# A change to a kernel

A Trainium2 kernel in raw Bass. Each change is traced through the code before it is run; then its result is given, and at the end why.

## The inputs

From the reference program:

~~~python
kernel_name = 'mk_adaln_attn_ffn_d1_seqx_r8_9083c5'
~~~

The reference program's inputs, by name, type and shape:

~~~text
x: float32 [64, 32, 128]
cond_1024: float32 [64, 128]
mask_Bx1x1xS_ff0: float32 [64, 1, 1, 32]
L0_cond_c_attn_w: float32 [128, 384]
L0_cond_c_attn_b: float32 [384]
L0_cond_c_proj_w: float32 [128, 128]
L0_cond_c_proj_b: float32 [128]
L0_cond_uk_w: float32 [128, 128]
L0_cond_uk_b: float32 [128]
L0_cond_uv_w: float32 [128, 128]
L0_cond_uv_b: float32 [128]
L0_attn_q_proj_w: float32 [128, 128]
L0_attn_k_proj_w: float32 [128, 128]
L0_attn_v_proj_w: float32 [128, 128]
L0_attn_b_proj_w: float32 [4, 128]
L0_attn_q_conv_w: float32 [128, 4]
L0_attn_k_conv_w: float32 [128, 4]
L0_attn_v_conv_w: float32 [128, 4]
L0_attn_fir_short_w: float32 [4, 32, 7]
L0_attn_fir_long_w: float32 [4, 32, 31]
L0_attn_alpha: float32 [4, 1]
L0_attn_gmix_w1: float32 [256, 128]
L0_attn_gmix_b1: float32 [256]
L0_attn_gmix_w2: float32 [16, 256]
L0_attn_gmix_b2: float32 [16]
L0_attn_o_norm_w: float32 [32]
L0_attn_o_proj_w: float32 [128, 128]
L0_cond2_WQ_w: float32 [128, 1024]
L0_cond2_WQ_b: float32 [1024]
L0_cond2_WK_w: float32 [128, 1024]
L0_cond2_WK_b: float32 [1024]
L0_cond2_WV_w: float32 [128, 1024]
L0_cond2_WV_b: float32 [1024]
L0_cond2_WO_w: float32 [1024, 128]
L0_cond2_WO_b: float32 [128]
L0_ffn_router_w: float32 [8, 128]
L0_ffn_router_b: float32 [8]
L0_ffn_fc1_w: float32 [8, 512, 128]
L0_ffn_fc1_b: float32 [8, 512]
L0_ffn_fc2_w: float32 [8, 128, 512]
L0_ffn_fc2_b: float32 [8, 128]
L0_ffn_layer_scale: float32 [8, 128]
~~~

## The kernel

This version passes the check below. Parts that the changes do not touch are left out, as marked.

~~~python
import numpy as np
import concourse.bass as bass
from concourse import mybir
from contextlib import ExitStack
NB, L, D = 64, 32, 128
N = NB * L
P = 128
T = N // P
J = P // L
CH = 4
NC = N // CH
H1, D1 = 16, 8
# ... lines 13 to 16 left out
C3 = H3 * D3 // P
K3 = L + 2
E, HID = 8, 512
HC = HID // P
CAP = int(1.2 * (N // E + 1))
SLOTS = E * CAP
TH, NH = T // 2, N // 2
AREA_A = 15200
AREA = AREA_A + 19744
XROWS = SLOTS + 2 * N
SP = -(-SLOTS // P)
YROWS = 3 * N + SLOTS
PADW = L + 3
NEG = -1e30
# ... lines 31 to 37 stand in the diff
           ("bpT", H2), ("gw1T", 2 * D), ("gw2T", 2 * H1), ("opT", D), ("wq3", C3 * P), ("wk3", C3 * P),
           ("wv3", C3 * P), ("wo3", C3 * P), ("rwT", E),
           ("cwq", 4), ("cwk", 4), ("cwv", 4),
           ("firs", 7), ("firl", 31), ("gb1", 2), ("onw", 1), ("bq3", C3), ("bk3", C3), ("bv3", C3), ("bo3", 1),
           ("fb1", E * HC), ("fb2", E), ("lsc", E),
           ("gb2r", H1), ("alphar", 4), ("rbr", E)]
def offsets(fields):
    at, out = 0, {}
    for name, width in fields:
        out[name] = (at, width)
        at += width
    return out, at
def program(nc, xT, w, cst, mask, fc1, fc2, xscr, yscr, nscr, vscr, uscr, zscr, out):
    fp32, i32 = mybir.dt.float32, mybir.dt.int32
    ALU, ACT, AX = mybir.AluOpType, mybir.ActivationFunctionType, mybir.AxisListType
# ... lines 53 to 55 left out
    with ctx:
# ... lines 57 to 62 left out
        XT = sb("XT", N)
        hT = sb("hT", N)
# ... lines 65 to 71 left out
        PS = ctx.enter_context(nc.psum_tensor("PS", [P, 8, 512], fp32))
# ... lines 73 to 75 left out
        def cs(name, a=0, b=None):
            o, n = co[name]
            return Cn[:, o + a:o + (n if b is None else b)]
# ... lines 79 to 81 left out
        def small(n):
            a = small_at[0]
            small_at[0] += n
            return SM[:, a:a + n]
        ident = cs("ident")
        def br(at, n):
            return AR[:, AREA_A + at:AREA_A + at + n]
        def bank(i, cols=512, at=0):
            return PS[:, i, at:at + cols]
# ... lines 91 to 105 left out
        mx1 = small(2 * H1).rearrange("p (r h) -> p r h", r=2)
        sm1 = small(H1)
        rs1 = small(H1)
# ... lines 109 to 131 left out
        beta, nk, nq, cf1, cf2 = (small(TH * H2).rearrange("p (h t) -> p h t", h=H2) for _ in range(5))
        gate, mu, sd, bmx = (small(TH * 16).rearrange("p (t r h) -> p t r h", t=TH, r=4) for _ in range(4))
        lmx, oms = (small(TH * 4).rearrange("p (t h) -> p t h", t=TH) for _ in range(2))
# ... lines 135 to 141 left out
        PTc = ar(6848, 512)
        PTd = ar(7360, 1024).rearrange("p (h i q) -> p h i q", h=H3, i=2)
        aT3 = ar(8384, 1024).rearrange("p (c n) -> p c n", c=C3)
        Pie3 = ar(9408, 64).rearrange("p (j h) -> p j h", j=J)
        PiT3 = AR[0:64, 9472:9600]
        YT = ar(9600, 128)
        EZ = ar(12304, SP * (D + 1)).rearrange("p (a c) -> p a c", a=SP)
        Y = ar(10240, T * (D + 1)).rearrange("p (t c) -> p t c", t=T)
        FW = br(0, 8192).rearrange("p (e s n) -> p e s n", e=E, s=2)
        mx3, sm3, rs3 = small(H3), small(H3), small(H3)
        LG = small(T * E).rearrange("p (t e) -> p t e", t=T)
        lm = small(T)
        OH = small(2 * T * E).rearrange("p (s t e) -> p s t e", s=2, t=T)
        tq = small(T * E).rearrange("p (t e) -> p t e", t=T)
# ... lines 156 to 164 stand in the diff
        XGT = ar(776, 2 * CAP).rearrange("p (r n) -> p r n", r=2)
        GH = ar(776 + 2 * CAP, 2 * HC * CAP).rearrange("p (r m n) -> p r m n", r=2, m=HC)
        YE = ar(776 + 10 * CAP, 2 * CAP).rearrange("p (r n) -> p r n", r=2)
        YO = ar(776 + 12 * CAP, 768).rearrange("p (r s c) -> p r s c", r=2, s=3)
# ... lines 169 to 174 stand in the diff
        s_img, s_imgsb = sem("img_ps"), sem("img_sb")
        s_qp, s_kp, s_qsw, s_ksw = sem("q_ps"), sem("k_ps"), sem("q_swz"), sem("k_swz")
        s_zero, s_k00 = sem("zeroed"), sem("k_img_slot")
        s_vie, s_z1p, s_z1 = sem("vie"), sem("z1_ps"), sem("z1_sb")
        s_ak, s_ak3, s_z2p, s_z2s, s_z2d, s_z2 = sem("ak_ps"), sem("ak_sb"), sem("z2_ps"), sem("z2_sb"), sem("z2_dram"), sem("z2_in")
        s_mk = sem("mask_sum")
        a_kx, a_s, a_s1, a_mx, a_s3, a_p, a_pn, a_xr = (sem(f"a_{n}") for n in ("kx", "s", "s1", "mx", "s3", "p", "pn", "xr"))
        a_pie, a_t, a_pt, a_v, a_vt, a_vx, a_pv, a_at, a_h, a_hs = (
            sem(f"a_{n}") for n in ("pie", "t", "pt", "v", "vt", "vx", "pv", "at", "h", "hs"))
        ch_v, ch_a = sem("dve_chain"), sem("act_chain")
        b_full, b_free = [sem(f"b_full{i}") for i in range(2)], [sem(f"b_free{i}") for i in range(2)]
        (b_pad, b_cv, b_silu, b_qm, b_qa, b_sq, b_coef, b_vb, b_gsc, b_vd, b_u0, b_nd, b_pn, b_solved, b_ud,
         b_fm, b_fa, b_fl, b_st, b_dev, b_dd, b_ddsq, b_dsq, b_std, b_stds, b_ee, b_exp, b_wts, b_mixp, b_mix, b_osq, b_ors, b_on,
         b_utm) = (sem(f"b_{n}") for n in (
             "pad cv silu qm qa sq coef vb gsc vd u0 nd pn solved ud fm fa fl st dev dd ddsq dsq std stds ee exp wts "
             "mixp mix osq ors on utm").split())
        (c_q, c_qs, c_k, c_ks, c_kx, c_t, c_ts, c_s, c_s1, c_mx, c_s3, c_p, c_pn, c_ptc, c_pie, c_ptd, c_pit, c_pits, c_pv, c_at,
         c_y, c_ys, c_yt, c_ytm, c_lg, c_zero) = (sem(f"c_{n}") for n in (
             "q qs k ks kx t ts s s1 mx s3 p pn ptc pie ptd pit pits pv at y ys yt ytm lg zero").split())
        (d_ex, d_exps, d_oh, d_cum, d_slot, d_sc, d_xt, d_xts, d_f1, d_f1s, d_f2, d_ye, d_yt, d_yts, d_x1t, d_x1s, d_out, d_fin,
         d_xz, d_fw, d_zt, d_yz, d_di) = (sem(f"d_{n}") for n in (
             "ex exps oh cum slot sc xt xts f1 f1s f2 ye yt yts x1t x1s out fin xz fw zt yz di").split())
# ... lines 197 to 205 left out
        def use(half, name, n=0):
            i = USES.index((half, name, n))
            return 6 + i % 2, b_full[i % 2], b_free[i % 2], i // 2 + 1
        def await_full(eng, *u):
            b, full, _, n = use(*u)
            eng.wait_ge(full, n)
            return b
        def await_freed(eng, *u):
            _, _, free, n = use(*u)
# ... lines 215 to 218 left out
        def _(sp):
# ... lines 220 to 257 left out
            sp.dma_start(xscr[0:full, :].rearrange("(a p) c -> p a c", p=P), EZ[:, 0:full // P, :]).then_inc(d_xz, 16)
            sp.dma_start(xscr[full:SLOTS, :], EZ[0:SLOTS - full, full // P, :]).then_inc(d_xz, 16)
            for a in range(0, 2 * N, 4 * P):
                sp.dma_start(yscr[a:a + 4 * P, :].rearrange("(a p) c -> p a c", p=P), EZ[:, 0:4, 0:D]).then_inc(d_yz, 16)
            sp.wait_ge(d_sc, 16 * 2 * T)
            for e in range(E):
                if e >= 2:
                    sp.wait_ge(d_di, e - 1)
                for s, (a, b) in enumerate(RPARTS):
                    sp.dma_start(XG[0:b - a, e % 2, s, :], xscr[e * CAP + a:e * CAP + b, :]).then_inc(d_xg[e % 2], 16)
            for r in range(2):
                sp.wait_ge(d_yd[r], 16 * 3 * E // 2)
            for c in range(CH):
                for s in range(2):
                    sp.dma_start(YG[:, s, 4 * c:4 * c + 4, :], yscr[s * N + c * NC:s * N + (c + 1) * NC, :].rearrange("(t p) c -> p t c", p=P)).then_inc(d_ga[c], 16)
# ... lines 273 to 277 left out
        def _(pool):
# ... lines 279 to 286 left out
            pool.tensor_tensor(vie, vimg[:, :].rearrange("p (b o) -> p b o", o=1).broadcast_to([P, NB, H1]),
                               cs("hm16").rearrange("p (o h) -> p o h", o=1).broadcast_to([P, NB, H1]), ALU.mult).then_inc(s_vie, 1)
            pool.wait_ge(s_am, 16 * J)
            pool.tensor_tensor(Mk[:, :, :], Mk[:, :, :], cs("nonc").rearrange("p (o k) -> p o k", o=1).broadcast_to([P, T, K1]), ALU.add).then_inc(s_mk, 1)
            hm4 = cs("hm4").rearrange("p (o h u) -> p o h u", o=1, u=1).broadcast_to([P, G1, 4, K1])
# ... lines 292 to 304 left out
            def shift(t):
                pool.wait_ge(a_mx, t + 1)
                pool.tensor_tensor(S2[:, t % 2], S2[:, t % 2], mx1[:, t % 2].rearrange("p (h o) -> p h o", o=1).broadcast_to([P, H1, K1]),
                                   ALU.subtract).then_inc(a_s3, 1)
            def values(t):
# ... lines 310 to 312 left out
                pool.tensor_tensor(Vx1[:, t % 2], Vt1, cs("hmv").rearrange("p (o c) -> p o c", o=1).broadcast_to([P, J, P]),
# ... lines 314 to 347 left out
            def deviations(half):
                pool.wait_ge(b_st, half + 1)
                for t in range(TH):
                    pool.tensor_tensor(DV[:, t].rearrange("p r (h c) -> p (r h) c", h=H2), BR[:, t, 0:3].rearrange("p r h c -> p (r h) c"),
                                       mu[:, t, 0:3].rearrange("p r (h o) -> p (r h) o", o=1).broadcast_to([P, 12, D2]), ALU.subtract).then_inc(b_dev, 1)
# ... lines 353 to 358 left out
            def zero3():
                pool.wait_ge(a_h, T)
                pool.wait_ge(a_s, T)
                pool.memset(kx3, 0.0).then_inc(c_zero, 1)
                pool.memset(EZ[:, :, 0:D], 0.0).then_inc(d_zt, 1)
                pool.tensor_copy(EZ[:, :, D], cs("empty")).then_inc(d_zt, 1)
                pool.tensor_copy(Y[:, :, D], cs("tok")).then_inc(c_zero, 1)
            def shift3(t):
                pool.wait_ge(c_mx, t + 1)
                pool.tensor_tensor(Sc, Sc, mx3.rearrange("p (h o) -> p h o", o=1).broadcast_to([P, H3, K3]), ALU.subtract).then_inc(c_s3, 1)
            def diag3(t):
                pool.wait_ge(c_ptc, t + 1)
                if t >= 1:
                    pool.wait_ge(c_pv, t)
                pool.tensor_tensor(PTd, PTc.rearrange("p (h o q) -> p h o q", h=H3, o=1).broadcast_to([P, H3, 2, L]),
                                   cs("jm2").rearrange("p (o i u) -> p o i u", o=1, u=1).broadcast_to([P, H3, 2, L]), ALU.mult).then_inc(c_ptd, 1)
            def tile3(t, pieces=()):
                if t >= 1:
                    diag3(t - 1)
                if t < T:
# ... lines 379 to 384 stand in the diff
                      (lambda h: short_sum(h, 5, 7),), (), (), (deviations,))
            for piece in PIECES[0]:
                piece(0)
            for i in range(1, TH):
                tile1(TH + 1 + i, PIECES[i])
            mix(0)
            zero3()
            for t in range(TH):
                tile3(t, PIECES[t])
# ... lines 394 to 407 stand in the diff
                pool.wait_ge(d_yts, e + 1)
                for s, (a, b) in enumerate(RPARTS):
                    pool.indirect_dma_start(out=yscr, out_offset=bass.IndirectOffsetOnAxis(ap=gI[0:b - a, 3 * e + s:3 * e + s + 1], axis=0),
                                            in_=YO[0:b - a, e % 2, s, :], in_offset=None).then_inc(d_yd[e % 2], 16)
        @block.tensor
        def _(pe):
            mm = pe.matmul
            def q_proj(n):
                pe.wait_ge(s_x[n], 16)
                mm(bank(n if n < 2 else 6), wt("wqkv", 0, D), XT[:, n * NC:(n + 1) * NC], start=True, stop=True).then_inc(s_qp, 1)
            def k_proj(n):
                mm(bank(2 + n if n < 2 else 7), wt("wqkv", D, 2 * D), XT[:, n * NC:(n + 1) * NC], start=True, stop=True).then_inc(s_kp, 1)
            pe.wait_ge(s_w, 16)
            mm(bank(4, NB), wt("ukT"), wt("condT"), start=True, stop=True)
            mm(bank(4, NB, NB), wt("uvT"), wt("condT"), start=True, stop=True).then_inc(s_img, 1)
# ... lines 423 to 426 left out
            for t in range(T):
                if t % 4 == 0 and t >= 8:
                    pe.wait_ge(s_z1, t // 4 - 1)
                ins = mm(PS[0:64, 6 + (t // 4) % 2, (t % 4) * P:(t % 4 + 1) * P], vie[:, J * t:J * t + J, :], wt("cproj"), start=True, stop=True)
                if t % 4 == 3:
                    ins.then_inc(s_z1p, 1)
            def image_values():
                pe.wait_ge(s_wb, 16)
                pe.wait_ge(s_z1, 4)
                for i, name in enumerate(("wk3", "wv3")):
                    for c in range(C3):
                        ins = mm(bank(6 + i, NB, NB * c), wt(name, c * P, (c + 1) * P), wt("condT"), start=True, stop=True)
                ins.then_inc(s_ak, 1)
            def image_output(r):
# ... lines 441 to 443 left out
                for i in range(8):
                    h = 8 * r + i
                    o = 64 * (h % 2)
                    ins = mm(PS[0:64, 6 + (h % 2), (i // 2) * P:(i // 2 + 1) * P], av3[o:o + 64, (h // 2) * NB:(h // 2 + 1) * NB],
                             wt("wo3", (h // 2) * P, (h // 2 + 1) * P)[o:o + 64], start=True, stop=True)
                ins.then_inc(s_z2p, 1)
            def scores(t):
# ... lines 451 to 456 left out
                for g in range(G1):
                    ins = mm(PS[:, g // 2, (g % 2) * 132:(g % 2 + 1) * 132], Qd[:, g, (t % TH) * P:(t % TH + 1) * P],
                             Kx[:, t % 2, g].rearrange("p h k -> p (h k)"), start=True, stop=True)
                ins.then_inc(a_s, 1)
            def v_rows(t):
# ... lines 462 to 466 left out
                for j in range(J):
                    ins = mm(PS[:, 3, j * P:(j + 1) * P], Xr[:, j].rearrange("p o n -> p (o n)"),
# ... lines 469 to 479 left out
            def weigh(t):
# ... lines 481 to 484 left out
                for j in range(J):
                    for g in range(G1):
                        ins = mm(PS[32 * g:32 * g + 32, 5, 32 * j:32 * j + 32], Vx1[:, t % 2, j, 32 * g:32 * g + 32],
                                 PT1[:, t % 2, g, 32 * j:32 * j + 32], start=True, stop=True)
                ins.then_inc(a_pv, 1)
            def project(t):
                pe.wait_ge(a_at, t + 1)
                mm(PS[:, 4, P:2 * P], Z1[:, t, :], PiT1[0:64, t % 2], start=True, stop=False)
                mm(PS[:, 4, P:2 * P], wt("cproj"), aT1[:, t % 2], start=False, stop=True).then_inc(a_h, 1)
# ... lines 494 to 513 left out
            def take(half, name, n=0):
                b, _, free, count = use(half, name, n)
                if count > 1:
                    pe.wait_ge(free, count - 1)
# ... lines 518 to 520 left out
            def proj(half):
# ... lines 522 to 524 left out
                for i, name in ((2, "v"), (1, "k"), (0, "q")):
                    for c in range(2):
# ... lines 527 to 529 left out
                        filled(mm(bank(b), wt(name + "pT"), hT[:, n * NC:(n + 1) * NC], start=True, stop=True), half, name, c)
            def v_turn(half):
# ... lines 532 to 539 left out
                for t in range(TH):
                    n = TH * half + t
                    ins = mm(bank(b, H2, H2 * t), hT[:, n * P:(n + 1) * P], wt("bpT"), start=True, stop=True)
                filled(ins, half, "beta")
            def norms(half):
                for i, name in ((1, "nk"), (0, "nq")):
                    pe.wait_ge(b_sq, 2 * half + 2 - i)
                    b = take(half, name)
                    for t in range(TH):
                        ins = mm(bank(b, H2, H2 * t), sqr[i][:, t * P:(t + 1) * P], cs("hm2"), start=True, stop=True)
                    filled(ins, half, name)
            def gram(half, name, lhs, rhs):
                for h in range(H2):
                    b = take(half, name, h)
                    for t in range(TH):
                        for f in range(2):
                            c0 = t * P + 64 * f
                            ins = mm(PS[64 * f:64 * f + 64, b, 64 * t:64 * t + 64], lhs[32 * h:32 * h + 32, c0:c0 + 64],
                                     rhs[32 * h:32 * h + 32, c0:c0 + 64], start=True, stop=True)
# ... lines 559 to 564 left out
            def gates(half):
                for n in range(4):
                    m, c = n // 2, n % 2
                    b = take(half, "g1", n)
                    filled(mm(bank(b), wt("gw1T", m * P, (m + 1) * P), hT[:, (2 * half + c) * NC:(2 * half + c + 1) * NC], start=True, stop=True), half, "g1", n)
# ... lines 570 to 572 left out
                for t in range(TH):
                    for m in range(2):
                        ins = mm(bank(b, H1, H1 * t), g1T[:, m, t * P:(t + 1) * P], wt("gw2T", m * H1, (m + 1) * H1), start=(m == 0), stop=(m == 1))
# ... lines 576 to 585 left out
            def read_out(half):
                pe.wait_ge(b_utm, 16 * (half + 1))
                for n in range(4):
                    c, f = n // 2, n % 2
                    b = take(half, "o", n)
                    for i in range(4):
                        for h in range(H2):
                            ins = mm(PS[64 * f:64 * f + 64, b, i * P + 32 * h:i * P + 32 * h + 32], GA[64 * f:64 * f + 64, h, 4 * c + i, :],
                                     UT[64 * f:64 * f + 64, h, 4 * c + i, :], start=True, stop=True)
                    filled(ins, half, "o", n)
            def out_proj(half):
# ... lines 597 to 602 left out
                for c in range(2):
                    await_freed(pe, half, "ot", c)
                    b = take(half, "op", c)
                    filled(mm(bank(b), wt("opT"), OT[:, c * NC:(c + 1) * NC], start=True, stop=True), half, "op", c)
            def proj3(t, name, done):
                x = XT[:, t * P:(t + 1) * P]
                for c in range(C3):
                    if name == "wk3" and c % 4 == 0:
                        pe.wait_ge(c_qs, 2 * t + 1 + c // 4)
                    ins = mm(PS[:, c // 4, (c % 4) * P:(c % 4 + 1) * P], wt(name, c * P, (c + 1) * P), x, start=True, stop=True)
# ... lines 613 to 619 left out
            def weigh3(t):
# ... lines 621 to 623 left out
                if t >= 1:
                    pe.wait_ge(c_ytm, t)
                    pe.wait_ge(c_lg, t)
                for f in range(2):
                    for h in range(H3):
                        o = 64 * (h % 2)
                        ins = mm(PS[o:o + 64, 4 + f, (h // 2) * 64:(h // 2 + 1) * 64], kt3[64 * f:64 * f + 64, 64 * h:64 * h + 64],
# ... lines 631 to 637 left out
            def scores3(t):
# ... lines 639 to 641 left out
                for j in range(J):
                    for c in range(C3):
                        ins = mm(PS[32 * j:32 * j + 32, 2 + c // 4, (c % 4) * 68:(c % 4 + 1) * 68], qs[:, c, 32 * j:32 * j + 32],
                                 kx3[:, c, j].rearrange("p h k -> p (h k)"), start=True, stop=True)
                ins.then_inc(c_s, 1)
            def output3(t):
                pe.wait_ge(c_at, 2 * t + 2)
                mm(bank(4, P), Z2[:, t * P:(t + 1) * P], PiT3, start=True, stop=False)
                for c in range(C3):
                    ins = mm(bank(4, P), wt("wo3", c * P, (c + 1) * P), aT3[:, c, :], start=False, stop=(c == C3 - 1))
                ins.then_inc(c_y, 1)
            def turn3(t):
                pe.wait_ge(c_ys, t + 1)
                pe.transpose(bank(5, P), YT, ident)
                mm(bank(5, E, P), YT, wt("rwT"), start=True, stop=True).then_inc(c_yt, 1)
# ... lines 657 to 676 left out
            for t in range(TH):
                tile1(t)
                if t in (1, 3):
                    image_output(t // 2)
            PIECES = ((proj,), (v_turn,), (norms,), (couplings,), (readings,), (gates, filters_turn), (), (read_out,))
            for t in range(TH, TH + 2):
                tile1(t)
            for piece in PIECES[0]:
                piece(0)
            for i in range(1, TH):
                tile1(TH + 1 + i, PIECES[i])
            tile1(T + 1)
            out_proj(0)
            pe.wait_ge(s_z2, 16)
# ... lines 691 to 702 stand in the diff
                for i in range(4):
# ... lines 704 to 710 stand in the diff
                if e:
                    pe.wait_ge(d_xts, e)
                for s, (a, b) in enumerate(RPARTS):
                    ins = pe.transpose(bank(0, b - a, a), XG[0:b - a, e % 2, s, 0:D], cs("ident")[0:b - a, 0:b - a])
                ins.then_inc(d_xt, 1)
            def hidden(e):
                pe.wait_ge(d_xts, e + 1)
                for m in range(HC):
                    if e:
                        pe.wait_ge(d_f1s, HC * (e - 1) + m + 1)
                    mm(bank(1 + m, CAP), FW[:, e, 0, m * P:(m + 1) * P], XGT[:, e % 2], start=True, stop=True).then_inc(d_f1, 1)
            def result(e):
                if e:
                    pe.wait_ge(d_ye, e)
                for m in range(HC):
                    pe.wait_ge(d_f1s, HC * e + m + 1)
                    ins = mm(bank(5, CAP), FW[:, e, 1, m * P:(m + 1) * P], GH[:, e % 2, m], start=(m == 0), stop=(m == HC - 1))
                ins.then_inc(d_f2, 1)
            def rows_out(e):
# ... lines 730 to 732 left out
                for s, (a, b) in enumerate(RPARTS):
# ... lines 734 to 736 left out
            for e in range(E):
                hidden(e)
                if e < E - 1:
# ... lines 740 to 743 left out
            rows_out(E - 1)
        @block.scalar
        def _(act):
# ... lines 747 to 761 left out
            def softexp(t):
# ... lines 763 to 765 left out
                A(P1[:, t % 2].rearrange("p h k -> p (h k)"), S2[:, t % 2].rearrange("p h k -> p (h k)"), ACT.Exp).then_inc(a_p, 1)
# ... lines 767 to 855 left out
            def gate_exp(half):
                act.wait_ge(b_ee, half + 1)
                A(gate, gate, ACT.Exp).then_inc(b_exp, 1)
# ... lines 859 to 873 left out
            def softexp3(t):
# ... lines 875 to 877 left out
                A(P3.rearrange("p h k -> p (h k)"), Sc.rearrange("p h k -> p (h k)"), ACT.Exp).then_inc(c_p, 1)
# ... lines 879 to 889 left out
            def out3(t):
# ... lines 891 to 893 left out
                A(Y[:, t, 0:D], bank(5, P), ACT.Copy).then_inc(c_ytm, 1)
            def tile3(t, pieces=()):
                if t < T:
                    if t == 0:
                        act.wait_ge(c_zero, 1)
# ... lines 899 to 936 left out
                      (lambda h: short_taps(h, 5, 7),), (gelus, rows_out), (), (variances,))
            for t in range(TH, TH + 2):
                tile1(t)
            for piece in PIECES[0]:
                piece(0)
            for i in range(1, TH):
                tile1(TH + 1 + i, PIECES[i])
            tile1(T + 1)
            for rest in (delta_variance, gate_exp, finish):
                rest(0)
            for t in range(TH):
                tile3(t, PIECES[t])
            for rest in (delta_variance, gate_exp, finish):
# ... lines 950 to 957 stand in the diff
                    A(GH[:, e % 2, m], bank(1 + m, CAP), ACT.Gelu, bias=wt("fb1", e * HC + m, e * HC + m + 1)).then_inc(d_f1s, 1)
        @block.vector
        def _(dve):
            chain = [0]
            def link(ins):
                chain[0] += 1
                ins.then_inc(ch_v, 1)
                dve.wait_ge(ch_v, chain[0])
            def q_swizzle(n):
                dve.wait_ge(s_qp, n + 1)
                qps = bank(n if n < 2 else 6).rearrange("p (t j n) -> p t j n", j=J, n=L)
                s = n % 2
                if n >= 2:
# ... lines 971 to 982 left out
            def mask1(t):
                dve.wait_ge(a_s, t + 1)
                for i in range(2):
                    dve.scalar_tensor_tensor(out=S2[:, t % 2, 8 * i:8 * i + 8, :], in0=PS[:, i, 0:264].rearrange("p (h k) -> p h k", h=8),
                                             scalar=float(1.0 / np.sqrt(np.float32(D1))),
                                             in1=cs("c01").rearrange("p (o k) -> p o k", o=1).broadcast_to([P, 8, K1]),
# ... lines 989 to 991 left out
                dve.tensor_reduce(mx1[:, t % 2], S2[:, t % 2], AX.X, ALU.max).then_inc(a_mx, 1)
# ... lines 993 to 998 left out
            def norm1(t):
                dve.wait_ge(a_p, t + 1)
                link(dve.tensor_reduce(sm1, P1[:, t % 2], AX.X, ALU.add))
                link(dve.reciprocal(rs1, sm1))
# ... lines 1003 to 1007 left out
                dve.tensor_tensor(Pie1[:, t % 2], sm1.rearrange("p (o h) -> p o h", o=1).broadcast_to([P, J, H1]),
                                  cs("jm4").rearrange("p (j o) -> p j o", o=1).broadcast_to([P, J, H1]), ALU.mult).then_inc(a_pie, 1)
# ... lines 1010 to 1034 left out
            def coefficients(half):
                for name in ("beta", "nk", "nq"):
                    await_freed(dve, half, name)
                dve.reciprocal(nq, nq)
                link(dve.reciprocal(nk, nk))
                link(dve.tensor_tensor(cf1, beta, nk, ALU.mult))
                dve.tensor_tensor(cf2, cf1, nk, ALU.mult).then_inc(b_coef, 1)
            def couple(half, name, lag=None):
                G, m = (GN, "maskn") if name == "gn" else (GA, "maska")
                for h in range(H2):
                    b = await_full(dve, half, name, h)
                    freed(dve.tensor_tensor(G[:, h], bank(b).rearrange("p (t n) -> p t n", n=64),
                                            cs(m).rearrange("p (o n) -> p o n", o=1).broadcast_to([P, TH, 64]), ALU.mult), half, name, h)
# ... lines 1048 to 1078 left out
            def stats(half):
# ... lines 1080 to 1082 left out
                for g in range(2):
                    t = slice(4 * g, 4 * g + 4)
                    x = BR[:, t, 0:3].rearrange("p t r h c -> p t (r h) c")
                    dve.tensor_reduce(bmx[:, t, 0:3].rearrange("p t r h -> p t (r h)"), x, AX.X, ALU.max)
                    link(dve.tensor_reduce(mu[:, t, 0:3].rearrange("p t r h -> p t (r h)"), x, AX.X, ALU.add))
                dve.tensor_scalar(mu[:, :, 0:3], mu[:, :, 0:3], 1.0 / D2, None, ALU.mult).then_inc(b_st, 1)
            def spreads(half):
                dve.wait_ge(b_dsq, TH * (half + 1))
                for g in range(2):
                    t = slice(4 * g, 4 * g + 4)
                    dve.tensor_reduce(sd[:, t, 0:3].rearrange("p t r h -> p t (r h)"), DV[:, t].rearrange("p t r (h c) -> p t (r h) c", h=H2), AX.X, ALU.add)
            def delta_stats(half):
                for n in range(4):
                    c, f = n // 2, n % 2
                    b = await_full(dve, half, "o", n)
                    o = slice(64 * f, 64 * f + 64)
# ... lines 1099 to 1102 left out
                for g in range(2):
                    t = slice(4 * g, 4 * g + 4)
                    link(dve.tensor_reduce(mu[:, t, 3], BR[:, t, 3], AX.X, ALU.add))
                    link(dve.tensor_scalar(mu[:, t, 3], mu[:, t, 3], 1.0 / D2, None, ALU.mult))
                    dve.tensor_tensor(DD[:, t], BR[:, t, 3], mu[:, t, 3].rearrange("p t (h o) -> p t h o", o=1).broadcast_to([P, 4, H2, D2]),
                                      ALU.subtract).then_inc(b_dd, 1)
                link(dve.tensor_reduce(bmx[:, :, 3], BR[:, :, 3], AX.X, ALU.max))
            def mixture(half):
                for g in range(2):
                    dve.wait_ge(b_ddsq, 2 * half + g + 1)
                    ins = dve.tensor_reduce(sd[:, 4 * g:4 * g + 4, 3], DD[:, 4 * g:4 * g + 4], AX.X, ALU.add)
# ... lines 1114 to 1121 left out
                link(dve.tensor_reduce(lmx, gate.rearrange("p t r h -> p t h r"), AX.X, ALU.max))
                bc = lambda x: x.rearrange("p t (o h) -> p t o h", o=1).broadcast_to([P, TH, 4, H2])
                dve.tensor_tensor(gate, gate, bc(lmx), ALU.subtract).then_inc(b_ee, 1)
            def mixed(half):
                bc = lambda x: x.rearrange("p t (o h) -> p t o h", o=1).broadcast_to([P, TH, 4, H2])
                dve.wait_ge(b_exp, half + 1)
                link(dve.tensor_reduce(lmx, gate.rearrange("p t r h -> p t h r"), AX.X, ALU.add))
                link(dve.reciprocal(lmx, lmx))
                dve.tensor_tensor(gate, gate, bc(lmx), ALU.mult).then_inc(b_wts, 1)
                dve.wait_ge(b_wts, half + 1)
                for r in (1, 2, 3):
                    for g in range(2):
                        t = slice(4 * g, 4 * g + 4)
# ... lines 1135 to 1140 left out
            def normalise(half):
                dve.wait_ge(b_osq, half + 1)
                link(dve.tensor_reduce(oms, OS, AX.X, ALU.add))
                dve.tensor_scalar(oms, oms, 1.0 / D2, 1e-5, ALU.mult, ALU.add).then_inc(b_ors, 1)
                dve.wait_ge(b_ors, 2 * half + 2)
                link(dve.reciprocal(oms, oms))
# ... lines 1147 to 1154 left out
            def keys3(t):
                dve.wait_ge(c_ks, 2 * t + 2)
                if t == 0:
                    dve.wait_ge(c_zero, 1)
                else:
                    dve.wait_ge(c_s, t)
                for f in range(2):
                    o = slice(64 * f, 64 * f + 64)
# ... lines 1163 to 1165 left out
            def mask3(t):
# ... lines 1167 to 1169 left out
                for i in range(2):
                    dve.scalar_tensor_tensor(out=Sc[:, 8 * i:8 * i + 8, :], in0=PS[:, 2 + i, 0:272].rearrange("p (h k) -> p h k", h=8), scalar=1.0 / 8.0,
                                             in1=cs("band").rearrange("p (o k) -> p o k", o=1).broadcast_to([P, 8, K3]), op0=ALU.mult, op1=ALU.add).then_inc(c_s1, 1)
                dve.wait_ge(c_s1, 2 * t + 2)
                dve.tensor_reduce(mx3, Sc, AX.X, ALU.max).then_inc(c_mx, 1)
            def norm3(t):
                dve.wait_ge(c_p, t + 1)
                link(dve.tensor_reduce(sm3, P3, AX.X, ALU.add))
                link(dve.reciprocal(rs3, sm3))
# ... lines 1179 to 1183 left out
                dve.tensor_tensor(Pie3, sm3.rearrange("p (o h) -> p o h", o=1).broadcast_to([P, J, H3]),
                                  cs("jm4").rearrange("p (j o) -> p j o", o=1).broadcast_to([P, J, H3]), ALU.mult).then_inc(c_pie, 1)
# ... lines 1186 to 1189 left out
            def logits3(t):
                dve.wait_ge(c_ytm, t + 1)
                dve.tensor_tensor(LG[:, t], bank(5, E, P), wt("rbr"), ALU.add).then_inc(c_lg, 1)
# ... lines 1193 to 1219 left out
            PIECES = {3: (coefficients, lambda h: couple(h, "gn", 20),), 4: (lambda h: couple(h, "ga"),), 7: (stats, gate_in, delta_stats, spreads)}
            BETWEEN = (lambda h: convolve(h, 2, "v"), lambda h: long_filter(h, 0, 5), lambda h: long_filter(h, 10, 15),
                       lambda h: long_filter(h, 28, 31), lambda h: solve(h, 0, 3), lambda h: solve(h, 6, 10), lambda h: solve(h, 15, 21), lambda h: None)
            INSIDE = (None, lambda h: convolve(h, 1, "k"), lambda h: long_filter(h, 5, 10), lambda h: long_filter(h, 15, 20), None,
                      lambda h: solve(h, 3, 6), lambda h: solve(h, 10, 15), lambda h: solve(h, 21, L - 1))
            BETWEEN[0](0)
            for i in range(1, TH):
                tile1(TH + 1 + i, PIECES.get(i, ()), INSIDE[i])
                BETWEEN[i](0)
            for rest in (mixture, mixed, normalise, residual):
                rest(0)
            zero_pads(1)
            for t in range(TH):
                tile3(t, PIECES.get(t, ()), INSIDE[t])
# ... lines 1234 to 1286 stand in the diff
            def rows_in(e):
                dve.wait_ge(d_xt, e + 1)
                if e >= 2:
# ... lines 1290 to 1296 stand in the diff
                dve.tensor_copy(gI[:, 3 * e:3 * e + 3], g).then_inc(d_di, 1)
            def result(e):
                dve.wait_ge(d_f2, e + 1)
                link(dve.tensor_scalar(YE[:, e % 2], bank(5, CAP), wt("fb2", e, e + 1), wt("lsc", e, e + 1), ALU.add, ALU.mult))
                dve.tensor_tensor(YE[:, e % 2], YE[:, e % 2], XGT[:, e % 2], ALU.add).then_inc(d_ye, 1)
            def rows_out(e):
                dve.wait_ge(d_yt, e + 1)
                if e >= 2:
                    dve.wait_ge(d_yd[e % 2], 16 * 3 * (e // 2))
                for s, (a, b) in enumerate(RPARTS):
                    ins = dve.tensor_copy(YO[0:b - a, e % 2, s, :], PS[0:b - a, 6, s * P:(s + 1) * P])
                ins.then_inc(d_yts, 1)
            rows_in(0)
            for e in range(E):
                if e < E - 1:
# ... lines 1312 to 1315 left out
            rows_out(E - 1)
            for t in range(T):
                dve.wait_ge(d_ga[t // 4], 16 * 2)
                link(dve.tensor_scalar(RO[:, t, :], YG[:, 0, t, :], tv[:, 0, t:t + 1], None, ALU.mult))
                link(dve.scalar_tensor_tensor(out=RO[:, t, :], in0=YG[:, 1, t, :], scalar=tv[:, 1, t:t + 1], in1=RO[:, t, :], op0=ALU.mult, op1=ALU.add))
                dve.tensor_tensor(RO[:, t, :], RO[:, t, :], X1[:, t, :], ALU.add).then_inc(d_fin, 1)
def constants():
    p = np.arange(P)
    j, q = p // L, p % L
    f = np.float32
    c = {}
    c["ident"] = np.eye(P)
    c["hm2"] = p[:, None] // D2 == np.arange(H2)[None]
    c["ones"] = np.ones((P, P))
    c["before"] = (p[:, None] < p[None])
    c["hm4"] = (p[:, None] % 32) // D1 == np.arange(4)[None]
    c["hmv"] = (p[:, None] // L == (p[None] % 32) // D1)
    c["hm16"] = p[:, None] // D1 == np.arange(H1)[None]
    c["jm4"] = j[:, None] == np.arange(J)[None]
    c["c01"] = np.arange(K1)[None] <= q[:, None] + 1
    c["nonc"] = -10000.0 * (1 - c["c01"])
    k64 = np.arange(64)
    same = (j[:, None] % 2) == (k64[None] // L)
    c["maskn"] = -1.0 * (same & (k64[None] % L < q[:, None]))
    c["maska"] = 1.0 * (same & (q[:, None] <= k64[None] % L))
    band = np.full((P, K3), NEG)
    band[:, 0] = 0
    band[:, 1:L + 1][np.abs(np.arange(L)[None] - q[:, None]) <= 1] = 0
    band[(q == 0) | (q == L - 1), L + 1] = 0
    c["band"] = band
    c["jm2"] = (j[:, None] % 2) == np.arange(2)[None]
# ... lines 1347 to 1353 stand in the diff
    return np.concatenate([c[n].astype(f) for n, _ in CONSTS], axis=1)
def kernel(**inputs):
    import concourse.bacc as bacc
    from concourse.bass_utils import run_bass_kernel_spmd
    i = {k: np.asarray(v) for k, v in inputs.items()}
    col = lambda a: a.reshape(-1, P).T
    row = lambda a: np.broadcast_to(a.reshape(1, -1), (P, a.size))
    order = lambda a: a.reshape(4, H2, -1)[[0, 1, 3, 2]].reshape(a.shape)
    A, G, S, F = "L0_cond_", "L0_attn_", "L0_cond2_", "L0_ffn_"
    w = {
        "wqkv": i[A + "c_attn_w"], "cproj": i[A + "c_proj_w"], "ukT": i[A + "uk_w"].T, "uvT": i[A + "uv_w"].T,
        "condT": i["cond_1024"].T, "qpT": i[G + "q_proj_w"].T, "kpT": i[G + "k_proj_w"].T, "vpT": i[G + "v_proj_w"].T,
        "bpT": i[G + "b_proj_w"].T, "gw1T": i[G + "gmix_w1"].T,
        "gw2T": order(i[G + "gmix_w2"]).T.reshape(2, P, H1).transpose(1, 0, 2).reshape(P, -1), "opT": i[G + "o_proj_w"].T,
# ... lines 1368 to 1372 left out
        "onw": np.tile(i[G + "o_norm_w"], H2).reshape(P, 1), "bq3": col(i[S + "WQ_b"]), "bk3": col(i[S + "WK_b"]), "bv3": col(i[S + "WV_b"]),
# ... lines 1374 to 1378 left out
    arrays = {
        "xT": np.ascontiguousarray(i["x"].reshape(N, D).T),
        "w": np.ascontiguousarray(np.concatenate([w[n] for n, _ in WEIGHTS], axis=1)),
        "cst": constants(),
        "mask": np.ascontiguousarray(i["mask_Bx1x1xS_ff0"].reshape(NB, L)),
        "fc1": np.ascontiguousarray(i[F + "fc1_w"].transpose(2, 0, 1)),
        "fc2": np.ascontiguousarray(i[F + "fc2_w"].transpose(2, 0, 1).reshape(HC, P, E, D).transpose(1, 2, 0, 3).reshape(P, E, HID)),
# ... lines 1386 to 1389 left out
    scratch = {"xscr": (XROWS, D + 1), "yscr": (YROWS, D), "nscr": (2, P, 1024), "vscr": (2, P, 1024), "uscr": (2, P, 1024), "zscr": (NB, H3, D)}
    aps += [nc.dram_tensor(k, s, f, kind="Internal").ap() for k, s in scratch.items()]
    o = nc.dram_tensor("out", (N, D), f, kind="ExternalOutput").ap()
# ... lines 1393 to 1395 left out
~~~

## The check

Each version is built for the chip and then run in the instruction-level simulator with its race detector on. The run must end, and the outputs must be finite and agree with the reference within bounds. A version can fail by a data race, a semaphore race, a deadlock, NaN or inf, wrong values, a read of memory that it has not written, or a refusal by the build. The simulator fills memory that was never written with NaN and refuses most reads of bytes that still belong to an earlier tile.

## Change 1, to the kernel above

~~~diff
--- before.py
+++ after.py
@@ -31,7 +31,7 @@
 EPS = 1e-9
 CONSTS = [("ident", P), ("hm2", H2), ("ones", P), ("before", P), ("hm4", G1), ("hmv", P), ("hm16", H1),
           ("jm4", J), ("c01", K1), ("nonc", K1), ("maskn", 64), ("maska", 64), ("band", K3), ("jm2", 2),
-          ("rank", E), ("ebase", E), ("dummy", 2 * T), ("seg", E * 2 * T), ("tok", T), ("empty", SP), ("slotix", 3)]
+          ("rank", E), ("ebase", E), ("dummy", 2 * T), ("seg8", E * 8), ("seg4", E * 4), ("seg16", E * T), ("tok", T), ("empty", SP), ("slotix", 3)]
 WEIGHTS = [("wqkv", 3 * D), ("cproj", D), ("ukT", D), ("uvT", D), ("condT", NB),
            ("bq1", 1), ("bk1", 1), ("ukb", 1), ("uvb", 1), ("cpb", 1), ("bv1r", D),
            ("qpT", D), ("kpT", D), ("vpT", D),
@@ -156,9 +156,8 @@
         tv = small(2 * T).rearrange("p (s t) -> p s t", s=2)
         tk = small(2 * T).rearrange("p (s t) -> p s t", s=2)
         vl = small(2 * T).rearrange("p (s t) -> p s t", s=2)
-        tot = small(2 * T * E)
-        run_ = small(2 * T * E)
-        pos = small(2 * T * E).rearrange("p (s t e) -> p s t e", s=2, t=T)
+        tot, run_, pos_ = (small(T * E) for _ in range(3))
+        carry, add = small(E), small(E)
         pown, keep, slot, sidx, gidx = (small(2 * T) for _ in range(5))
         sI, gI = (small(2 * T).bitcast(i32) for _ in range(2))
         XG = ar(0, 6 * (D + 1)).rearrange("p (r s c) -> p r s c", r=2, s=3)
@@ -169,6 +168,7 @@
         X1 = br(8192, N).rearrange("p (t c) -> p t c", t=T)
         YG = br(10240, 2 * N).rearrange("p (s t c) -> p s t c", s=2, t=T)
         RO = br(14336, N).rearrange("p (t c) -> p t c", t=T)
+        ROUTES = [(0, 8), (8, 12), (12, 16)]
         RPARTS = [(0, P), (P, 2 * P), (2 * P, CAP)]
         s_w, s_wb, s_c, s_am = sem("weights_in"), sem("more_weights_in"), sem("consts_in"), sem("mask_in")
         s_x = [sem(f"x{c}_in") for c in range(CH)]
@@ -379,6 +379,10 @@
                     shift3(t)
                 for piece in pieces:
                     piece(1)
+            def scatter(s, a, b):
+                for t in range(a, b):
+                    pool.indirect_dma_start(out=xscr, out_offset=bass.IndirectOffsetOnAxis(ap=sI[:, s * T + t:s * T + t + 1], axis=0),
+                                            in_=Y[:, t, :], in_offset=None).then_inc(d_sc, 16)
             for t in range(TH + 2):
                 tile1(t)
             PIECES = ((), (q_sum,), (lambda h: short_sum(h, 1, 3),), (v_scaled, couplings, lambda h: short_sum(h, 3, 5)),
@@ -394,14 +398,19 @@
             mix(1)
             for t in range(TH, T + 1):
                 tile3(t)
-            pool.wait_ge(d_slot, 1)
-            pool.wait_ge(d_xz, 16 * 2)
-            pool.wait_ge(c_zero, 2)
+                for k, (a, b) in enumerate(ROUTES[:2]):
+                    if t == b + 3:
+                        if k == 0:
+                            pool.wait_ge(d_xz, 16 * 2)
+                            pool.wait_ge(c_zero, 2)
+                        pool.wait_ge(d_slot, k + 1)
+                        pool.wait_ge(c_ytm, b)
+                        scatter(0, a, b)
             pool.wait_ge(c_ytm, T)
-            for s in range(2):
-                for t in range(T):
-                    pool.indirect_dma_start(out=xscr, out_offset=bass.IndirectOffsetOnAxis(ap=sI[:, s * T + t:s * T + t + 1], axis=0),
-                                            in_=Y[:, t, :], in_offset=None).then_inc(d_sc, 16)
+            pool.wait_ge(d_slot, 3)
+            scatter(0, *ROUTES[2])
+            pool.wait_ge(d_slot, 4)
+            scatter(1, 0, T)
             pool.wait_ge(d_yz, 16 * 8)
             for e in range(E):
                 pool.wait_ge(d_di, e + 1)
@@ -691,12 +700,19 @@
             for t in range(TH):
                 tile3(t, PIECES[t])
             out_proj(1)
+            def count(k, s, a, b):
+                pe.wait_ge(d_oh, k + 1)
+                ohf = OH[:, s, a:b].rearrange("p t e -> p (t e)")
+                bk, c0 = (1 if s else 6), a * E
+                mm(bank(bk, (b - a) * E, c0), cs("before"), ohf, start=True, stop=True)
+                mm(bank(bk, (b - a) * E, c0 + T * E), cs("ones"), ohf, start=True, stop=True).then_inc(d_cum, 1)
             for t in range(TH, T + 1):
                 tile3(t)
-            pe.wait_ge(d_oh, 1)
-            ohf = OH[:, :, :, :].rearrange("p s t e -> p (s t e)")
-            mm(bank(1, 2 * T * E), cs("before"), ohf, start=True, stop=True)
-            mm(bank(2, 2 * T * E), cs("ones"), ohf, start=True, stop=True).then_inc(d_cum, 1)
+                for k, (a, b) in enumerate(ROUTES[:2]):
+                    if t == b + 2:
+                        count(k, 0, a, b)
+            count(2, 0, *ROUTES[2])
+            count(2, 1, 0, T)
             for c in range(CH):
                 if c >= 1:
                     pe.wait_ge(d_x1s, c)
@@ -704,7 +720,7 @@
                     t = 4 * c + i
                     ins = pe.transpose(bank(7, P, i * P), XT[:, t * P:(t + 1) * P], ident)
                 ins.then_inc(d_x1t, 1)
-            pe.wait_ge(d_slot, 1)
+            pe.wait_ge(d_slot, 4)
             pe.wait_ge(d_fw, 32)
             def rows_in(e):
                 pe.wait_ge(d_xg[e % 2], 16 * 3 * (e // 2 + 1))
@@ -950,8 +966,10 @@
                 rest(1)
             for t in range(TH, T + 1):
                 tile3(t)
-            act.wait_ge(d_ex, 1)
-            A(LG, LG, ACT.Exp).then_inc(d_exps, 1)
+                for k, (a, b) in enumerate(ROUTES):
+                    if t == min(b + 1, T):
+                        act.wait_ge(d_ex, k + 1)
+                        A(LG[:, a:b], LG[:, a:b], ACT.Exp).then_inc(d_exps, 1)
             for e in range(E):
                 for m in range(HC):
                     act.wait_ge(d_f1, HC * e + m + 1)
@@ -1234,53 +1252,79 @@
                 BETWEEN[t](1)
             for rest in (mixture, mixed, normalise, residual):
                 rest(1)
+            def probabilities(a, b):
+                link(dve.tensor_reduce(lm[:, a:b], LG[:, a:b], AX.X, ALU.max))
+                dve.tensor_tensor(LG[:, a:b], LG[:, a:b], by_expert(lm, a, b), ALU.subtract).then_inc(d_ex, 1)
+            def by_expert(x, a, b):
+                return x[:, a:b].rearrange("p (t o) -> p t o", o=1).broadcast_to([P, b - a, E])
+            def picks(k, a, b):
+                rk = cs("rank").rearrange("p (o e) -> p o e", o=1).broadcast_to([P, b - a, E])
+                l, q, m = LG[:, a:b], tq[:, a:b], lm[:, a:b]
+                dve.wait_ge(d_exps, k + 1)
+                link(dve.tensor_reduce(m, l, AX.X, ALU.add))
+                link(dve.reciprocal(m, m))
+                link(dve.tensor_tensor(l, l, by_expert(lm, a, b), ALU.mult))
+                for s in range(2):
+                    link(dve.tensor_reduce(tv[:, s, a:b], l, AX.X, ALU.max))
+                    link(dve.tensor_tensor(q, l, by_expert(tv[:, s], a, b), ALU.is_equal))
+                    link(dve.tensor_tensor(q, q, rk, ALU.mult))
+                    link(dve.tensor_reduce(tk[:, s, a:b], q, AX.X, ALU.max))
+                    link(dve.tensor_tensor(OH[:, s, a:b], rk, by_expert(tk[:, s], a, b), ALU.is_equal))
+                    if s == 0:
+                        link(dve.scalar_tensor_tensor(out=l, in0=OH[:, 0, a:b], scalar=-4.0, in1=l, op0=ALU.mult, op1=ALU.add))
+                link(dve.tensor_tensor(m, tv[:, 0, a:b], tv[:, 1, a:b], ALU.add))
+                link(dve.tensor_scalar(m, m, EPS, None, ALU.add))
+                link(dve.reciprocal(m, m))
+                link(dve.tensor_tensor(tv[:, :, a:b], tv[:, :, a:b], m.rearrange("p (o t) -> p o t", o=1).broadcast_to([P, 2, b - a]), ALU.mult))
+                link(dve.tensor_scalar(vl[:, :, a:b], tv[:, :, a:b], EPS, None, ALU.is_gt))
+                for s in range(2):
+                    ins = dve.tensor_tensor(OH[:, s, a:b], OH[:, s, a:b], by_expert(vl[:, s], a, b), ALU.mult)
+                ins.then_inc(d_oh, 1)
+            def place(k, s, a, b):
+                n = b - a
+                bk, c0 = (1 if s else 6), a * E
+                dve.wait_ge(d_cum, k + 1)
+                tt, rn, ps = (x[:, 0:E * n] for x in (tot, run_, pos_))
+                pt = ps.rearrange("p (t e) -> p t e", e=E)
+                link(dve.tensor_copy(tt.rearrange("p (e t) -> p e t", e=E), bank(bk, n * E, c0 + T * E).rearrange("p (t e) -> p e t", e=E)))
+                link(dve.tensor_tensor_scan(out=rn, data0=cs(f"seg{n}"), data1=tt, initial=0.0, op0=ALU.mult, op1=ALU.add))
+                link(dve.tensor_tensor(rn, rn, tt, ALU.subtract))
+                link(dve.tensor_tensor(pt, rn.rearrange("p (e t) -> p t e", e=E), bank(bk, n * E, c0).rearrange("p (t e) -> p t e", e=E), ALU.add))
+                link(dve.tensor_tensor(pt, pt, carry.rearrange("p (o e) -> p o e", o=1).broadcast_to([P, n, E]), ALU.add))
+                if s == 0:
+                    link(dve.tensor_reduce(add, tt.rearrange("p (e t) -> p e t", e=E), AX.X, ALU.add))
+                    dve.tensor_tensor(carry, carry, add, ALU.add)
+                u = slice(s * T + a, s * T + b)
+                link(dve.tensor_tensor(pt, pt, OH[:, s, a:b], ALU.mult))
+                link(dve.tensor_reduce(pown[:, u], pt, AX.X, ALU.add))
+                link(dve.tensor_tensor(pt, OH[:, s, a:b], cs("ebase").rearrange("p (o e) -> p o e", o=1).broadcast_to([P, n, E]), ALU.mult))
+                link(dve.tensor_reduce(slot[:, u], pt, AX.X, ALU.add))
+                link(dve.tensor_scalar(keep[:, u], pown[:, u], float(CAP), None, ALU.is_lt))
+                link(dve.tensor_tensor(keep[:, u], keep[:, u], vl[:, s, a:b], ALU.mult))
+                link(dve.tensor_tensor(slot[:, u], slot[:, u], pown[:, u], ALU.add))
+                link(dve.tensor_tensor(slot[:, u], slot[:, u], keep[:, u], ALU.mult))
+                link(dve.tensor_scalar(pown[:, u], keep[:, u], -1.0, 1.0, ALU.mult, ALU.add))
+                link(dve.tensor_tensor(sidx[:, u], pown[:, u], cs("dummy", s * T + a, s * T + b), ALU.mult))
+                link(dve.tensor_tensor(sidx[:, u], sidx[:, u], slot[:, u], ALU.add))
+                dve.tensor_copy(sI[:, u], sidx[:, u]).then_inc(d_slot, 1)
+                link(dve.tensor_tensor(tv[:, s, a:b], tv[:, s, a:b], keep[:, u], ALU.mult))
+            link(dve.memset(carry, 0.0))
             for t in range(TH, T + 1):
                 tile3(t)
+                for k, (a, b) in enumerate(ROUTES[:2]):
+                    if t == b:
+                        dve.wait_ge(c_lg, b)
+                        probabilities(a, b)
+                    if t == b + 1:
+                        picks(k, a, b)
+                    if t == b + 3:
+                        place(k, 0, a, b)
+            a, b = ROUTES[2]
             dve.wait_ge(c_lg, T)
-            eb = lambda x: x.rearrange("p (t o) -> p t o", o=1).broadcast_to([P, T, E])
-            rk = cs("rank").rearrange("p (o e) -> p o e", o=1).broadcast_to([P, T, E])
-            link(dve.tensor_reduce(lm, LG, AX.X, ALU.max))
-            dve.tensor_tensor(LG, LG, eb(lm), ALU.subtract).then_inc(d_ex, 1)
-            dve.wait_ge(d_exps, 1)
-            link(dve.tensor_reduce(lm, LG, AX.X, ALU.add))
-            link(dve.reciprocal(lm, lm))
-            link(dve.tensor_tensor(LG, LG, eb(lm), ALU.mult))
-            for s in range(2):
-                link(dve.tensor_reduce(tv[:, s], LG, AX.X, ALU.max))
-                link(dve.tensor_tensor(tq, LG, eb(tv[:, s]), ALU.is_equal))
-                link(dve.tensor_tensor(tq, tq, rk, ALU.mult))
-                link(dve.tensor_reduce(tk[:, s], tq, AX.X, ALU.max))
-                link(dve.tensor_tensor(OH[:, s], rk, eb(tk[:, s]), ALU.is_equal))
-                if s == 0:
-                    link(dve.scalar_tensor_tensor(out=LG, in0=OH[:, 0], scalar=-4.0, in1=LG, op0=ALU.mult, op1=ALU.add))
-            link(dve.tensor_tensor(lm, tv[:, 0], tv[:, 1], ALU.add))
-            link(dve.tensor_scalar(lm, lm, EPS, None, ALU.add))
-            link(dve.reciprocal(lm, lm))
-            link(dve.tensor_tensor(tv, tv, lm.rearrange("p (o t) -> p o t", o=1).broadcast_to([P, 2, T]), ALU.mult))
-            link(dve.tensor_scalar(vl, tv, EPS, None, ALU.is_gt))
-            dve.tensor_tensor(OH, OH, vl.rearrange("p s (t o) -> p s t o", o=1).broadcast_to([P, 2, T, E]), ALU.mult).then_inc(d_oh, 1)
-            dve.wait_ge(d_cum, 1)
-            totv = tot.rearrange("p (e s t) -> p e s t", e=E, s=2)
-            ohe = OH[:, :, :, :].rearrange("p s t e -> p e s t")
-            link(dve.tensor_copy(totv, bank(2, 2 * T * E).rearrange("p (s t e) -> p e s t", s=2, t=T)))
-            link(dve.tensor_tensor_scan(out=run_, data0=cs("seg"), data1=tot, initial=0.0, op0=ALU.mult, op1=ALU.add))
-            link(dve.tensor_tensor(run_, run_, tot, ALU.subtract))
-            link(dve.tensor_tensor(pos, run_.rearrange("p (e s t) -> p s t e", e=E, s=2), bank(1, 2 * T * E).rearrange("p (s t e) -> p s t e", s=2, t=T), ALU.add))
-            st = lambda x: x.rearrange("p (s t) -> p s t", s=2)
-            link(dve.tensor_tensor(pos, pos, OH, ALU.mult))
-            link(dve.tensor_reduce(st(pown), pos, AX.X, ALU.add))
-            eb4 = cs("ebase").rearrange("p (o u e) -> p o u e", o=1, u=1).broadcast_to([P, 2, T, E])
-            link(dve.tensor_tensor(pos, OH, eb4, ALU.mult))
-            link(dve.tensor_reduce(st(slot), pos, AX.X, ALU.add))
-            link(dve.tensor_scalar(keep, pown, float(CAP), None, ALU.is_lt))
-            link(dve.tensor_tensor(st(keep), st(keep), vl, ALU.mult))
-            link(dve.tensor_tensor(slot, slot, pown, ALU.add))
-            link(dve.tensor_tensor(tv, tv, st(keep), ALU.mult))
-            link(dve.tensor_tensor(slot, slot, keep, ALU.mult))
-            link(dve.tensor_scalar(pown, keep, -1.0, 1.0, ALU.mult, ALU.add))
-            link(dve.tensor_tensor(sidx, pown, cs("dummy"), ALU.mult))
-            link(dve.tensor_tensor(sidx, sidx, slot, ALU.add))
-            dve.tensor_copy(sI, sidx).then_inc(d_slot, 1)
+            probabilities(a, b)
+            picks(2, a, b)
+            place(2, 0, a, b)
+            place(3, 1, 0, T)
             for c in range(CH):
                 dve.wait_ge(d_x1t, c + 1)
                 dve.tensor_copy(X1[:, 4 * c:4 * c + 4, :].rearrange("p t c -> p (t c)"), bank(7)).then_inc(d_x1s, 1)
@@ -1290,7 +1334,7 @@
                     dve.wait_ge(d_ye, e - 1)
                 dve.tensor_copy(XGT[:, e % 2], bank(0, CAP)).then_inc(d_xts, 1)
                 g = gidx[:, 3 * e:3 * e + 3]
-                link(dve.tensor_scalar(g, cs("slotix"), run_[:, e * 2 * T + T:e * 2 * T + T + 1], float(N), ALU.is_ge, ALU.mult))
+                link(dve.tensor_scalar(g, cs("slotix"), carry[:, e:e + 1], float(N), ALU.is_ge, ALU.mult))
                 for s, (a, b) in enumerate(RPARTS):
                     ins = dve.tensor_tensor(g[0:b - a, s:s + 1], g[0:b - a, s:s + 1], XG[0:b - a, e % 2, s, D:D + 1], ALU.add)
                 link(ins)
@@ -1347,7 +1391,8 @@
     c["rank"] = np.broadcast_to(E - np.arange(E), (P, E))
     c["ebase"] = np.broadcast_to(CAP * np.arange(E), (P, E))
     c["dummy"] = SLOTS + P * np.arange(2 * T)[None] + p[:, None]
-    c["seg"] = np.broadcast_to(np.arange(E * 2 * T) % (2 * T) != 0, (P, E * 2 * T))
+    for n in (8, 4, 16):
+        c[f"seg{n}"] = np.broadcast_to(np.arange(E * n) % n != 0, (P, E * n))
     c["tok"] = P * np.arange(T)[None] + p[:, None]
     c["empty"] = 2 * N + P * np.arange(SP)[None] + p[:, None]
     c["slotix"] = P * np.arange(3)[None] + p[:, None]
~~~

### Trace

1. Hunks in order.
   - CONSTS: "seg" (256 columns) becomes seg8/seg4/seg16 (64+32+128 columns).
   - Small buffers: tot, run_ and pos_ become 128 columns each; carry and add (8 each) are new.
   - ROUTES is added: (0,8), (8,12), (12,16).
   - Pool: `scatter` is issued inside the tile3 loop, with waits on d_xz, c_zero, d_slot and c_ytm.
   - PE: `count` writes bank 6 (s=0) or bank 1 (s=1), reads OH, waits d_oh, increments d_cum; the later wait becomes `pe.wait_ge(d_slot, 4)`.
   - ACT: three partial Exp calls on LG.
   - DVE: probabilities, picks and place run per route; d_ex, d_oh and d_slot count higher.
   - DVE rows_in: the `carry` column replaces a `run_` column. The seg constants are rebuilt.

2. Space and names. The three old arrays took 768 columns and the new set takes 3*128+16 = 400. The constants shrink by 32 columns. `cs(f"seg{n}")` is called with n = 8, 4, 4, 16, and `for n in (8, 4, 16)` fills all three names with E*n entries, which match `tt`. `cs("dummy", s * T + a, s * T + b)` resolves to `Cn[:, o + a:o + b]`, so it is as wide as u.

3. PSUM columns. With s=0, route 0 writes bank 6 columns 0:64 and 128:192; route 1 writes 64:96 and 192:224; route 2 writes 96:128 and 224:256. With s=1, bank 1 takes 0:128 and 128:256. Each matmul is its own start/stop group. The Trainium skill's PSUM page says a first matmul clears the written bits of the bank and leaves the data, so the neighbouring columns survive.

4. Does PE write bank 6 while another engine is in it? Banks 6 and 7 serve `use()` until out_proj(1). DVE issues residual(1) before the tile loop, and `picks` raises d_oh only after later linked work, so `pe.wait_ge(d_oh, k + 1)` places count(0) behind it. The printed tile3 functions use banks 0 to 5, and tile3 ran beside the halves that owned 6 and 7.
   - count(1) waits d_oh 2, raised in picks(1) at t=13. place(0) at t=11 read bank 6 through linked instructions, so those reads have finished.
   - count(2,0) waits d_oh 3, raised after the loop, beyond place(1) at t=15.
   - count(2,1) touches bank 1 while place(2) may read bank 6, which is another bank. Tile 15's readers of bank 1 lie behind `dve.wait_ge(c_lg, T)`, which precedes d_oh 3.
   - Later, hidden(0) overwrites bank 1 and rows_out(0) overwrites bank 6. Both follow d_slot 4, which place(3) raises after its linked PSUM reads.

5. Counts. d_cum goes 1, 2, 3, 4 for count(0), count(1), count(2,0), count(2,1), and place waits k+1 = 1, 2, 3, 4 with matching (s,a,b). d_ex and d_exps go 1, 2, 3. ACT fires at t = 9, 13 and min(17,16) = 16. d_slot goes 1 to 4; Pool waits 1, 2, 3, 4. d_sc receives 8+4+4+16 = 32 increments of 16, equal to SP's `16 * 2 * T`.

6. Is there a cycle among the in-order engines?
   - DVE t=8: c_lg 8 needs logits3(7). The loop ends at t = T and the old code waited c_lg T after it, so logits lag by at most one tile and 8 is reached.
   - ACT t=9 waits d_ex 1, issued by DVE at t=8.
   - DVE t=9 waits d_exps 1, behind ACT tile3(9).
   - PE t=10 waits d_oh 1, issued by DVE at t=9; PE has already issued tile3(10).
   - DVE t=11 waits d_cum 1, issued by PE at t=10.
   - Pool t=11 waits d_slot 1. DVE tile3(11) needs shift3(11) and diag3(10), both in Pool's tile3(11), ahead of this wait.
   - Middle trip, route 1: 12, 13, 14, 15, 15 with the same spacing. Route 2: DVE after the loop raises d_ex 3, ACT runs at t=16, then PE after its loop.
   - The full tile3 bodies on DVE and ACT are left out. The printed waits give no back edge, and each blocked engine has already issued its share of that tile.

7. Do DVE chains without a link read stale data? In probabilities the subtract carries d_ex; the next writer of lm waits d_exps, which ACT raises after d_ex. In picks both final OH writes precede d_oh, and place reads OH only after d_cum, which follows d_oh. `dve.tensor_tensor(carry, carry, add, ALU.add)` has no link, yet the following linked instructions on the strict-FIFO VectorE finish after it. The next reader of carry is in a later place. carry starts from `link(dve.memset(carry, 0.0))`, so it is never read unwritten. add is written through a link before use.

8. LG concurrency: ACT's Exp covers LG[:, 0:8] while DVE logits3 writes LG[:, 8] or later, which are disjoint bytes. sI columns written by place(1) are 8:12, while the route-0 DMAs read columns 0:8. Y[:, 0:8] is read after `pool.wait_ge(c_ytm, b)` and ACT then writes only later tiles. The tok column is covered by c_zero 2.

9. The removed Pool block held waits d_slot 1, d_xz 32, c_zero 2 and c_ytm T. The first three now stand before scatter(0,0,8), and c_ytm 8, 12, 16 stand before the slices that need them. Does any scatter hit xscr before its fill? `pool.wait_ge(d_xz, 16 * 2)` comes first. Scatter rows are distinct slots or distinct dummy rows. What SP waits on before issuing the fill is left out.

10. Values. The old scan ran per expert over s=0 tiles and then s=1 tiles. The new one takes the exclusive scan within [a,b), adds carry, then adds the route's totals for s=0 only. place(3,1,0,T) starts from the complete s=0 total, so positions agree. In rows_in the old column `e*2T + T` of the exclusive scan was that same s=0 total, and carry is not changed for s=1. tv is scaled by keep after sidx; keep is not altered between.

11. Operand legality: place's PSUM adds have one PSUM input and one SBUF input, and Pool touches no PSUM. The counting matmul's moving slice `OH[:, s, a:b]` is contiguous in (t e), at most 128 columns.

12. No failure follows from the printed lines. The riskiest access is the early count into bank 6, closed by `pe.wait_ge(d_oh, k + 1)`, which stands behind residual(1) and the linked place reads. What remains is an ordering across the omitted tile3 bodies. The forecast is a pass.

Verdict before the run: it passes the check (chance of passing: 84 in 100).

### Result

The version passed the check.

## Why change 1 passed

A near version failed with a data race:

~~~text
PsumBankConflict: PSUM bank conflict (core 0): DVE READ(PS) and the earlier PE WRITE(PS) both use PSUM bank 6, partitions 0-31, and nothing orders them: the earlier instruction is PE instruction #2714 and engine DVE is only synchronized with PE instructions through #2712.
Prior Instruction I-4021 :  PE Matmult out=[dt.float32@PS_set+3456:[[4096, 128], [1, 128]]] in=[dt.float32@SM_set+1120:[[2464, 128], [1, 128]], dt.float32@Cn_set+132:[[1081, 128], [1, 128]]] start_tensor_calc=True stop_tensor_calc=True tile_size=(128, 128) tile_position=(0, 0)  update:S[d_cum]++1
[cut]
~~~

From that version to this one:

~~~diff
--- before.py
+++ after.py
@@ -704,7 +704,7 @@
                 pe.wait_ge(d_oh, k + 1)
                 ohf = OH[:, s, a:b].rearrange("p t e -> p (t e)")
-                c0 = 256 * s + a * E
-                mm(bank(6, (b - a) * E, c0), cs("before"), ohf, start=True, stop=True)
-                mm(bank(6, (b - a) * E, c0 + T * E), cs("ones"), ohf, start=True, stop=True).then_inc(d_cum, 1)
+                bk, c0 = (1 if s else 6), a * E
+                mm(bank(bk, (b - a) * E, c0), cs("before"), ohf, start=True, stop=True)
+                mm(bank(bk, (b - a) * E, c0 + T * E), cs("ones"), ohf, start=True, stop=True).then_inc(d_cum, 1)
             for t in range(TH, T + 1):
                 tile3(t)
@@ -1283,12 +1283,12 @@
             def place(k, s, a, b):
                 n = b - a
-                c0 = 256 * s + a * E
+                bk, c0 = (1 if s else 6), a * E
                 dve.wait_ge(d_cum, k + 1)
                 tt, rn, ps = (x[:, 0:E * n] for x in (tot, run_, pos_))
                 pt = ps.rearrange("p (t e) -> p t e", e=E)
-                link(dve.tensor_copy(tt.rearrange("p (e t) -> p e t", e=E), bank(6, n * E, c0 + T * E).rearrange("p (t e) -> p e t", e=E)))
+                link(dve.tensor_copy(tt.rearrange("p (e t) -> p e t", e=E), bank(bk, n * E, c0 + T * E).rearrange("p (t e) -> p e t", e=E)))
                 link(dve.tensor_tensor_scan(out=rn, data0=cs(f"seg{n}"), data1=tt, initial=0.0, op0=ALU.mult, op1=ALU.add))
                 link(dve.tensor_tensor(rn, rn, tt, ALU.subtract))
-                link(dve.tensor_tensor(pt, rn.rearrange("p (e t) -> p t e", e=E), bank(6, n * E, c0).rearrange("p (t e) -> p t e", e=E), ALU.add))
+                link(dve.tensor_tensor(pt, rn.rearrange("p (e t) -> p t e", e=E), bank(bk, n * E, c0).rearrange("p (t e) -> p t e", e=E), ALU.add))
                 link(dve.tensor_tensor(pt, pt, carry.rearrange("p (o e) -> p o e", o=1).broadcast_to([P, n, E]), ALU.add))
                 if s == 0:
~~~

The place most easily broken is the pair `count(2, 0, *ROUTES[2])` and `count(2, 1, 0, T)`. Both pass `pe.wait_ge(d_oh, k + 1)` at the same value, 3, so PE goes straight on to the second. Meanwhile DVE's `place(2, 0, a, b)` waits only for d_cum 3, which the first count raises, and reads its totals.

What keeps this right is `bk, c0 = (1 if s else 6), a * E`: the second count writes bank 1 while DVE reads bank 6.

The near version used `c0 = 256 * s + a * E` in bank 6 for both. The message names a write at element 3456 = 6·512 + 384, and 384 = 256 + 128: the s = 1 "ones" matmul, PE #2714. DVE is synchronized through #2712, which fits the s = 0 "ones" matmul. Columns were disjoint, but the bank was shared.

The rule comes from the message and the Trainium skill's PSUM page: two engines in one bank and quadrant need an order, even at disjoint columns.

Bank 1 looks free because d_oh 3 follows `dve.wait_ge(c_lg, T)`; its tile 15 readers are partly left out. `place(3, 1, 0, T)` reads it after d_cum 4.

On a chip. No chip run of this version is shown, and a pass in the simulator leaves that open.

The trace in hindsight. The forecast was right. Step 4 decided it: "count(2,1) touches bank 1 while place(2) may read bank 6, which is another bank" is the very pair the near run reports. Step 12 put the greatest risk elsewhere, on the early counts and `pe.wait_ge(d_oh, k + 1)`; that wait cannot separate the last two counts, since both need 3, and the bank choice does. Recounted and holding: 768 against 400 columns, 32 fewer constants, 32 scatters, d_cum to 4. Steps 4 and 6 rest partly on left-out tile3 bodies, as does step 9 on the waits before SP's fill; the pass settles these doubts for the simulator only.

To carry over. When one batched PSUM result is split into several matmul groups, check whether a later group is issued without waiting for the reader of an earlier one, while that reader does not wait for the later group either; if so, the two need an order or different banks or quadrants, since disjoint columns do not suffice.
